# A change to a kernel

A Trainium2 kernel in raw Bass. Each change is traced through the code before it is run; then its result is given, and at the end why.

## The inputs

From the reference program:

~~~python
kernel_name = 'mk_adaln_d1_jaxref_r8_2e1a45'
~~~

The reference program's inputs, by name, type and shape:

~~~text
L0_attn_hidden_states: float32 [1, 1024, 512]
L0_attn_w_qkv: float32 [512, 6144]
L0_attn_w_o: float32 [4096, 512]
L0_ffn_gate_qweight: int32 [64, 1376]
L0_ffn_gate_scales: float16 [4, 1376]
L0_ffn_gate_zeros: int32 [4, 172]
L0_ffn_up_qweight: int32 [64, 1376]
L0_ffn_up_scales: float16 [4, 1376]
L0_ffn_up_zeros: int32 [4, 172]
L0_ffn_down_qweight: int32 [172, 512]
L0_ffn_down_scales: float16 [11, 512]
L0_ffn_down_zeros: int32 [11, 64]
L0_c: float32 [1, 512]
L0_wmod: float32 [512, 3072]
~~~

## The kernel

This version passes the check below. Parts that the changes do not touch are left out, as marked.

~~~python
import numpy as np
import concourse.bass as bass
from concourse import mybir
F32 = mybir.dt.float32
F32R = mybir.dt.float32r
F16 = mybir.dt.float16
I32 = mybir.dt.int32
ALU = mybir.AluOpType
ACT = mybir.ActivationFunctionType
P = 128
S = 1024
H = 512
NH, NKV, D = 32, 8, 128
G = NH // NKV
NT = S // P
KT = H // P
HALF = 512
INTER = 1376
PACK = 8
NC_FULL, C_LAST = INTER // P, INTER % P
NCH = NC_FULL + 1
# ... lines 22 to 24 left out
PAIRS = NKV // 2
UNITS = 2 * NT
BLOCKS = NT * (NT + 1)
A, B = 0, 1
USES = ([("k", A, 0), ("v", A, 0), ("v", B, 0)] + [("q", A, g) for g in range(G)]
        + [("q", A, g) for g in range(G)] + [("q", B, g) for g in range(G)] + [("k", B, 0)]
# ... lines 31 to 36 stand in the diff
FILL = {}
for _i in range(G):
    FILL[(A, _i)] = [(0, ("q", A, _i, 1), USE_QA1 + _i)]
    FILL[(A, G + _i)] = [(0, ("q", B, _i, 0), USE_QB0 + _i)]
    FILL[(B, _i)] = [(0, ("q", B, _i, 1), USE_QB1 + _i)]
FILL[(A, NT - 1)] += [(1, ("k", B, 0, 0), USE_KB), (2, ("k", B, 0, 1), USE_KB)]
GROUPS = HEAD_GROUPS + [f[1] for hd in range(2) for i in range(NT) for f in FILL.get((hd, i), [])]
NG = len(GROUPS)
# ... lines 45 to 51 left out
def group_index(kind, hd, n, half):
    return GROUPS.index((kind, hd, n, half))
def block_index(hd, i, s):
    return hd * (BLOCKS // 2) + i * (i + 1) // 2 + s
# ... lines 56 to 64 stand in the diff
    return (B, 0) if hd == A else None
def score_banks(i):
    n = (i + 1) * P
    return [max(256, min(n, 512))] + ([max(256, n - 512)] if n > 512 else [])
def build(nc, x_in, w_qkv, w_o, qw, sc, zr, c_in, w_mod, sqrt_dist, head_table, ident_in, shift_in, out):
    at = [((nc.sbuf_base if not callable(nc.sbuf_base) else nc.sbuf_base()) + 63) // 64 * 64]
    def place(name, shape, dtype, offset=None):
        size = int(np.prod(shape[1:])) * mybir.dt.size(dtype)
        where = at[0] if offset is None else offset
        if offset is None:
            at[0] += (size + 31) // 32 * 32
        return nc.alloc_sbuf_tensor_at(name, shape, dtype, offset=where)
    x = place("x", [P, NT, H], F32)
# ... lines 78 to 90 stand in the diff
    k_hi = place("k_hi", [P, S], F32R)
    k_lo = place("k_lo", [P, S], F32R)
# ... lines 93 to 105 stand in the diff
    sdist = place("sdist", [P, S], F32)
    gate_a = place("gate_a", [P, H], F32)
    table = place("table", [P, PAIRS, 3, 2, G], F32)
    consts = place("consts", [P, 3, 2, G], F32)
    low = place("low", [P, 2, G], F32)
    shift = place("shift", [P, 2, G], F32)
    rowsum = place("rowsum", [P, 2, G], F32)
# ... lines 113 to 154 stand in the diff
    sem = lambda name: nc.alloc_semaphore(name)
    waits_passed = sem("waits_passed")
    x_in_sem = [sem(f"x_loaded{t}") for t in range(NT)]
    c_loaded = sem("c_loaded")
    consts_loaded = sem("consts_loaded")
    mod_loaded = [sem(f"mod_loaded{m}") for m in range(6)]
    silu_step = sem("silu_step")
# ... lines 162 to 177 stand in the diff
    wo_loaded = sem("wo_loaded")
    wo_scaled = sem("wo_scaled")
    wo_hi_done = sem("wo_hi_done")
    wo_ready = sem("wo_ready")
    head_consts = sem("head_consts")
    proj_done = sem("proj_done")
    proj_hi = sem("proj_hi")
    proj_split = sem("proj_split")
    s_done = sem("s_done")
# ... lines 187 to 193 left out
    pt_split = sem("pt_split")
    pv_done = sem("pv_done")
    o_hi_done = sem("o_hi_done")
    o_split = sem("o_split")
    y_done = sem("y_done")
    x_added = sem("x_added")
# ... lines 200 to 219 left out
    def alone(eng):
        eng.sem_inc(waits_passed, 1)
    W3 = w_qkv.rearrange("(k p) n -> p k n", p=P)
    def use_columns(u, it):
        kind, hd, g = USES[u]
# ... lines 225 to 230 stand in the diff
        @block.sync
        def _(sp):
# ... lines 233 to 238 stand in the diff
                def load_wo(hd):
                    sp.wait_ge(wo_ready, (it * 2 + hd) * G + 1)
                    alone(sp)
                    rows = bass.ds(it * (2 * G * D) + hd * G * D, G * D)
                    sp.dma_start(wo_raw[:, :, :], w_o[rows, :].rearrange("(g p) n -> p g n", p=P)
                                 ).then_inc(wo_loaded, 16)
                for u in range(NU):
                    slot = u % RING
                    sp.wait_ge(w_ready, it * NU + (u + 1))
                    alone(sp)
                    sp.dma_start(w_raw[:, slot, :, :], W3[:, :, bass.ds(use_columns(u, it), P)]
                                 ).then_inc(w_loaded[slot], 16)
                    if u == 2:
# ... lines 252 to 259 stand in the diff
                alone(sp)
                for m in range(2):
# ... lines 262 to 270 left out
                    sp.dma_start(z4[:, par, m, :, 0:width // PACK],
                                 zr[m][:, bass.ds(c * (P // PACK), width // PACK)].unsqueeze(0)
                                 .to_broadcast([P, KT, width // PACK])).then_inc(gu_loaded[par], 16)
# ... lines 274 to 277 left out
            def load_down(c):
                par, rows = c % 2, (ROWS if c < NC_FULL else C_LAST // PACK)
                sp.dma_start(qd[0:rows * PACK, par, :],
                             qw[2][c * ROWS:c * ROWS + rows, :].unsqueeze(1).to_broadcast([rows, PACK, H])
                             ).then_inc(d_loaded[par], 16)
                sp.dma_start(sd[:, par, :], sc[2][c:c + 1, :].to_broadcast([P, H])
# ... lines 284 to 289 stand in the diff
                load_down(c)
            for t in range(NT):
                sp.wait_ge(fin_ready, t + 1)
                sp.dma_start(out[t * P:(t + 1) * P, :], fin[:, t % 2, :]).then_inc(out_stored[t % 2], 16)
            for i in range(2):
                sp.wait_ge(out_stored[i], 16 * (NT // 2))
# ... lines 296 to 301 stand in the diff
                    pool.tensor_tensor(wo_raw[:, g, :], wo_raw[:, g, :], gate_a[:, :], ALU.mult
                                       ).then_inc(wo_scaled, 1)
                def split_use(u):
                    slot = u % RING
                    pool.wait_ge(w_loaded[slot], it * (NU // RING * 16) + (u // RING + 1) * 16)
                    pool.wait_ge(proj_done, it * NG + (LAST_GROUP[u - RING] + 2 if u >= RING else 1))
                    alone(pool)
                    pool.tensor_scalar(w_hi[:, slot, :, :], w_raw[:, slot, :, :], 1.0, 1.0, ALU.mult, ALU.mult
                                       ).then_inc(w_hi_done, 1)
                    pool.wait_ge(w_hi_done, it * NU + (u + 1))
                    pool.tensor_tensor(w_lo[:, slot, :, :], w_raw[:, slot, :, :], r32(w_hi[:, slot, :, :]),
                                       ALU.subtract).then_inc(w_ready, 1)
                def normalise(hd, i, g):
                    pool.wait_ge(inv_ready, it * (UNITS * G) + ((hd * NT + i) * G + g + 1))
                    alone(pool)
# ... lines 317 to 340 stand in the diff
                                   wf[:, m, 0:KT * width].rearrange("p (k n) -> p k n", k=KT),
                                   r32(gu_hi[:, par, m, :, 0:width]), ALU.subtract).then_inc(wf_split, 1)
            def lo_activation(n, c, half, width):
                pool.wait_ge(act_hi, n + 1)
                tok = slice(half * HALF, (half + 1) * HALF)
                pool.tensor_tensor(t_lo[0:width, c, tok], act2[0:width, half, :], r32(t_hi[0:width, c, tok]),
                                   ALU.subtract).then_inc(act_split, 1)
# ... lines 348 to 358 left out
            for c in range(NCH):
                n = P if c < NC_FULL else C_LAST
                pool.wait_ge(wf_hi, 2 * NCH + c + 1)
                pool.tensor_tensor(d_lo[0:n, c % 2, :], wf[0:n, c % 2, :], r32(d_hi[0:n, c % 2, :]),
                                   ALU.subtract).then_inc(wf_split, 1)
        @block.scalar
# ... lines 365 to 387 stand in the diff
                    act.wait_ge(proj_done, it * NG + (G_i + 2))
                    bank = ps[:, G_i % 4 if G_i < len(HEAD_GROUPS) else M_BANK, :]
                    tok = slice(half * HALF, (half + 1) * HALF)
                    if kind == "q":
                        ins = nc.scalar.activation(q_hi[:, n, tok], bank, ACT.Copy,
                                                   scale=consts[:, 0, hd, n:n + 1])
                    elif kind == "k":
                        ins = nc.scalar.activation(k_hi[:, tok], bank, ACT.Copy)
                    else:
                        ins = nc.scalar.activation(v_hi[:, :, n, :],
                                                   bank[:, 0:2 * D].rearrange("p (a d) -> p a d", a=2), ACT.Copy)
                    ins.then_inc(proj_hi, 1)
                def exponential(hd, i, g):
                    n = (hd * NT + i) * G + g
                    act.wait_ge(shift_ready, it * (UNITS * G) + (n + 1))
                    rows = probs[:, i % 2, g, 0:(i + 1) * P]
                    nc.scalar.activation(rows, rows, ACT.Exp, scale=consts[:, 2, hd, g:g + 1],
                                         bias=shift[:, i % 2, g:g + 1],
# ... lines 406 to 409 left out
                for g in range(G):
                    exponential(A, 0, g)
                for hd in range(2):
# ... lines 413 to 424 stand in the diff
                            waiting = []
                            for slot, grp, _u in FILL.get((hd, i), []):
                                if slot == s:
                                    project_hi(*grp)
                            if nxt:
                                waiting = [g for g in range(G) if score_slots(hd, i)[g] == s]
                        for g in waiting:
                            exponential(*nxt, g)
                        if i == 0:
                            act.wait_ge(y_done, it * UNITS + hd * NT + 1)
                            for g in range(G):
                                act.wait_ge(wo_scaled, it * (2 * G) + (hd * G + g + 1))
# ... lines 437 to 446 stand in the diff
                    act.wait_ge(up_done, n // 2 * 2 - 2)
                nc.scalar.activation(gu_hi[:, par, m, :, 0:width],
                                     wf[:, m, 0:KT * width].rearrange("p (k n) -> p k n", k=KT), ACT.Copy
# ... lines 450 to 475 left out
            for t in range(NT):
# ... lines 477 to 479 left out
                nc.scalar.activation(o16[:, t % 2, :], ps[:, t, :], ACT.Copy).then_inc(o16_done, 1)
        @block.vector
        def _(dve):
            dve.sem_inc(wo_ready, 1)
            dve.sem_inc(proj_split, 1)
            dve.sem_inc(s_biased, 2)
            dve.sem_inc(pt_split, 2)
            dve.sem_inc(o_split, 1)
            dve.sem_inc(x_added, 1)
            dve.sem_inc(wf_ready, 4)
            dve.memset(eps_col[:, :], EPS).then_inc(silu_step, 1)
            dve.wait_ge(silu_exp, 1)
            dve.tensor_scalar(c_tmp[:, 1, :], c_tmp[:, 0, :], 1.0, None, ALU.add).then_inc(silu_step, 1)
            dve.wait_ge(silu_step, 2)
            dve.reciprocal(c_tmp[:, 2, :], c_tmp[:, 1, :]).then_inc(silu_step, 1)
            dve.wait_ge(silu_step, 3)
            dve.tensor_tensor(silu_c[:, :], c_col[:, :], c_tmp[:, 2, :], ALU.mult).then_inc(silu_step, 1)
# ... lines 497 to 557 stand in the diff
                    G_i = group_index(kind, hd, n, half)
                    dve.wait_ge(proj_hi, it * NG + (G_i + 1))
                    bank = ps[:, G_i % 4 if G_i < len(HEAD_GROUPS) else M_BANK, :]
                    tok = slice(half * HALF, (half + 1) * HALF)
                    if kind == "q":
                        ins = dve.scalar_tensor_tensor(out=q_lo[:, n, tok], in0=bank,
                                                       scalar=consts[:, 0, hd, n:n + 1],
                                                       in1=r32(q_hi[:, n, tok]), op0=ALU.mult, op1=ALU.subtract)
                    elif kind == "k":
                        ins = dve.tensor_tensor(k_lo[:, tok], bank, r32(k_hi[:, tok]), ALU.subtract)
                    else:
                        ins = dve.tensor_tensor(v_lo[:, :, n, :],
                                                bank[:, 0:2 * D].rearrange("p (a d) -> p a d", a=2),
                                                r32(v_hi[:, :, n, :]), ALU.subtract)
                    ins.then_inc(proj_split, 1)
                def bias_and_minimum(hd, i, g, blocks_before):
                    n = (hd * NT + i) * G + g
                    dve.wait_ge(s_done, it * (UNITS * G) + (n + 1))
                    dve.wait_ge(t_done, it * BLOCKS + (blocks_before + 1))
                    alone(dve)
                    w = (i + 1) * P
                    bank = 2 * (g % 2)
# ... lines 580 to 584 left out
                    dve.wait_ge(s_biased, it * (UNITS * G) + (n + 3))
                    dve.tensor_tensor(shift[:, i % 2, g:g + 1], low[:, i % 2, g:g + 1],
                                      consts[:, 1, hd, g:g + 1], ALU.mult).then_inc(shift_ready, 1)
                def invert(hd, i, g):
                    dve.wait_ge(exp_done, it * (UNITS * G) + ((hd * NT + i) * G + g + 1))
# ... lines 590 to 595 stand in the diff
                    "p a c h g -> p (a c) h g")).then_inc(head_consts, 1)
                dve.wait_ge(head_consts, it + 1)
                for grp in HEAD_GROUPS:
                    project_lo(*grp)
                for g in range(G):
                    bias_and_minimum(A, 0, g, 0)
                for g in range(G):
                    invert(A, 0, g)
                for hd in range(2):
# ... lines 605 to 616 stand in the diff
                            if nxt:
                                fresh = [g for g in range(G) if score_slots(hd, i)[g] == s]
                                for g in fresh:
                                    bias_and_minimum(*nxt, g, block_index(hd, i, 0))
# ... lines 621 to 629 left out
                        if i == 0:
                            for g in range(G):
                                dve.wait_ge(wo_hi_done, it * (2 * G) + (hd * G + g + 1))
                                ins = dve.tensor_tensor(wo_lo[:, g, :], wo_raw[:, g, :], r32(wo_hi[:, g, :]),
                                                        ALU.subtract)
                                ins.then_inc(wo_ready, 1)
                        n = hd * NT + i
                        dve.wait_ge(o_hi_done, it * UNITS + (n + 1))
                        dve.tensor_tensor(o_lo[:, :], ps[:, O_BANK, :], r32(o_hi[:, :]), ALU.subtract
# ... lines 639 to 648 stand in the diff
                n_dq[0] += 1
                dve.wait_ge(loaded, count)
                size = groups * width
                nv = nib[0:rows, 0:size].rearrange("p (k n) -> p k n", k=groups)
                zv = znib[0:rows, 0, 0:size]
# ... lines 654 to 680 left out
            def ffn_chunk(c, par, width, following):
                for half in range(2):
# ... lines 683 to 691 left out
                        dve.wait_ge(act_split, n - 1)
# ... lines 693 to 698 stand in the diff
                    dequantise_gu(c + 1, (c + 1) % 2, P if c + 1 < NC_FULL else C_LAST)
                ffn_chunk(c, c % 2, width, 0)
            for c in range(NCH):
                n = P if c < NC_FULL else C_LAST
                def free(c=c):
                    dve.wait_ge(wf_split, 2 * NCH + c - 1)
# ... lines 705 to 710 stand in the diff
                    dve.wait_ge(out_stored[t % 2], 16 * (t // 2))
                dve.tensor_tensor(fin[:, t % 2, :], o16[:, t % 2, :], gate_b[:, :], ALU.mult).then_inc(fin_step, 1)
                dve.wait_ge(fin_step, t + 1)
                dve.tensor_tensor(fin[:, t % 2, :], fin[:, t % 2, :], x[:, t, :], ALU.add).then_inc(fin_ready, 1)
        @block.tensor
# ... lines 716 to 722 stand in the diff
                    pe.matmul(out_ap, l_hi, r_hi, start=(n == 0), stop=False)
# ... lines 724 to 754 stand in the diff
                    in_head = G_i < len(HEAD_GROUPS)
                    if in_head and G_i < 4:
                        pe.wait_ge(s_biased, it * (UNITS * G) + (1 + G_i // 2))
                    elif in_head:
                        pe.wait_ge(proj_split, it * NG + (G_i - 4 + 2))
                    else:
                        pe.wait_ge(proj_split, it * NG + (G_i + 1))
                    bank = ps[:, G_i % 4 if in_head else M_BANK, :]
                    tok = slice(half * HALF, (half + 1) * HALF)
                    slot = use % RING
                    if kind == "v":
                        pe.wait_ge(w_ready, it * NU + (use + 2 + RING))
                        tt = slice(n * P, (n + 1) * P)
                        ins = products(bank[:, 0:2 * D],
                                       [(h_hi[:, k, tt], h_lo[:, k, tt], w_hi[:, slot:slot + 2, k, :],
                                         w_lo[:, slot:slot + 2, k, :]) for k in range(KT)])
                    else:
                        pe.wait_ge(w_ready, it * NU + (use + 1 + RING))
                        ins = products(bank, [(w_hi[:, slot, k, :], w_lo[:, slot, k, :], h_hi[:, k, tok],
                                               h_lo[:, k, tok]) for k in range(KT)])
                    ins.then_inc(proj_done, 1)
                def score(hd, i, g):
                    n = (hd * NT + i) * G + g
                    half = i // 4
# ... lines 779 to 784 left out
                    for b, width in enumerate(score_banks(i)):
                        keys = slice(b * 512, b * 512 + width)
                        ins = products(ps[:, 2 * (g % 2) + b, 0:width],
                                       [(q_hi[:, g, lo], q_lo[:, g, lo], k_hi[:, keys], k_lo[:, keys])])
                    ins.then_inc(s_done, 1)
                def transpose_block(hd, i, s):
                    b = block_index(hd, i, s)
                    pe.wait_ge(pt_split, it * BLOCKS + (b + 1))
                    for g in range(G):
                        if s == 0:
                            pe.wait_ge(normed, it * (UNITS * G) + ((hd * NT + i) * G + g + 1))
                        ins = pe.transpose(ps[:, T_BANK + b % 2, g * P:(g + 1) * P],
                                           probs[:, i % 2, g, s * P:(s + 1) * P], ident[:, :])
                    ins.then_inc(t_done, 1)
                def attend(hd, i, s):
                    b = block_index(hd, i, s)
                    pe.wait_ge(pt_split, it * BLOCKS + (b + 3))
# ... lines 802 to 808 stand in the diff
                    ins.then_inc(pv_done, 1)
                    return ins
                def output_product(n, groups_before):
                    pe.wait_ge(o_split, it * UNITS + (n + 2))
                    pe.wait_ge(wo_ready, it * (2 * G) + ((n // NT + 1) * G + 1))
                    pe.wait_ge(x_added, it * UNITS + (n + 1))
                    pe.wait_ge(proj_split, it * NG + (groups_before + 1))
                    cols = [slice(g * P, (g + 1) * P) for g in range(G)]
                    products(ps[:, M_BANK, :], [(o_hi[:, cols[g]], o_lo[:, cols[g]], wo_hi[:, g, :], wo_lo[:, g, :])
                                                for g in range(G)]).then_inc(y_done, 1)
# ... lines 819 to 823 left out
                for g in range(G):
                    score(A, 0, g)
                for hd in range(2):
# ... lines 827 to 833 stand in the diff
                                if slot == s:
                                    pe.wait_ge(x_added, it * UNITS + max(n, 1))
                                    project(*grp, use)
                                    done += 1
                            if nxt:
                                for g in range(G):
                                    if score_slots(hd, i)[g] == s:
# ... lines 841 to 858 stand in the diff
                        products(ps[0:width, 2 * (n % 4) + m, :],
                                 [(gu_hi[:, par, m, k, 0:width], gu_lo[:, par, m, k, 0:width],
                                   h_hi[:, k, tok], h_lo[:, k, tok]) for k in range(KT)]).then_inc(done, 1)
            pe.wait_ge(act_ready, 2 * NCH)
            pe.wait_ge(act_split, 2 * NCH)
            for c in range(NCH):
                rows, par = (P if c < NC_FULL else C_LAST), c % 2
                pe.wait_ge(wf_split, 2 * NCH + c + 1)
                for t in range(NT):
                    tok = slice(t * P, (t + 1) * P)
# ... lines 869 to 871 left out
                    ins = pe.matmul(ps[:, t, :], l2, r1, start=False, stop=(c == NCH - 1))
                    if c == NCH - 1:
                        ins.then_inc(y2_done, 1)
                if c < NCH - 1:
                    ins.then_inc(d_used, 1)
def kernel(**inputs):
# ... lines 878 to 896 left out
    shifts = _np.concatenate([_np.broadcast_to(4 * (p % PACK), (P, 1)),
# ... lines 898 to 916 left out
~~~

## The check

Each version is built for the chip and then run in the instruction-level simulator with its race detector on. The run must end, and the outputs must be finite and agree with the reference within bounds. A version can fail by a data race, a semaphore race, a deadlock, NaN or inf, wrong values, a read of memory that it has not written, or a refusal by the build. The simulator fills memory that was never written with NaN and refuses most reads of bytes that still belong to an earlier tile.

## Change 1, to the kernel above

~~~diff
--- before.py
+++ after.py
@@ -31,6 +31,9 @@
         + [("q", B, g) for g in range(G)])
 NU = len(USES)
 RING = 4
+LAG = 2
+LNF = 4
+PT = 3
 USE_QA1, USE_QB0, USE_KB, USE_QB1 = 7, 11, 15, 16
 HEAD_GROUPS = ([("k", A, 0, h) for h in range(2)] + [("v", A, t, 0) for t in range(NT)]
                + [("q", A, g, 0) for g in range(G)])
@@ -56,9 +59,13 @@
 def score_slots(hd, i):
     if hd == A and i == NT - 1:
         return [3, 4, 5, 6]
-    return {0: [0, 0, 1, 1], 1: [0, 0, 1, 2]}.get(i, [0, 1, 2, 3])
+    return {0: [0, 0, 1, 1], 1: [0, 0, 1, 2], 4: [0, 1, 3, 4], 5: [0, 1, 3, 4], 6: [0, 2, 3, 5]}.get(i, [0, 1, 2, 3])
 def wo_slot(hd, i):
-    return 3 if (hd, i) == (A, NT - 1) else 1
+    return i + 1
+def slots(i):
+    return range(i + 1 + LAG)
+def uses_of(unit):
+    return sorted({f[2] for f in FILL.get(unit, [])}) if unit else []
 def next_unit(hd, i):
     if i + 1 < NT:
         return hd, i + 1
@@ -78,13 +85,13 @@
     h_hi = place("h_hi", [P, KT, S], F32R)
     h_lo = place("h_lo", [P, KT, S], F32R)
     ident = place("ident", [P, P], F32)
-    gate_b = place("gate_b", [P, H], F32)
     mod_cols = place("mod_cols", [P, 4, KT], F32)
     stats = place("stats", [P, NT, 6], F32)
     moments = place("moments", [P, NT, 2], F32)
     std = place("std", [P, NT], F32)
     rstd = place("rstd", [P, NT], F32)
     eps_col = place("eps_col", [P, 1], F32)
+    silu_c = place("silu_c", [P, KT], F32)
     base = at[0]
     q_hi = place("q_hi", [P, G, S], F32R)
     q_lo = place("q_lo", [P, G, S], F32R)
@@ -93,13 +100,15 @@
     v_hi = place("v_hi", [P, 2, NT, D], F32R)
     v_lo = place("v_lo", [P, 2, NT, D], F32R)
     probs = place("probs", [P, 2, G, S], F32)
-    pt_hi = place("pt_hi", [P, 2, G * P], F32R)
-    pt_lo = place("pt_lo", [P, 2, G * P], F32R)
+    pt_hi = place("pt_hi", [P, PT, G * P], F32R)
+    pt_lo = place("pt_lo", [P, PT, G * P], F32R)
     o_hi = place("o_hi", [P, G * P], F32R)
     o_lo = place("o_lo", [P, G * P], F32R)
+    ring_at = at[0]
     w_raw = place("w_raw", [P, RING, KT, P], F32)
     w_hi = place("w_hi", [P, RING, KT, P], F32R)
     w_lo = place("w_lo", [P, RING, KT, P], F32R)
+    wo_raw_at = at[0]
     wo_raw = place("wo_raw", [P, G, H], F32)
     wo_hi = place("wo_hi", [P, G, H], F32R)
     wo_lo = place("wo_lo", [P, G, H], F32R)
@@ -113,42 +122,51 @@
     inv = place("inv", [P, 2, G], F32)
     assert at[0] <= (nc.sbuf_usable_end() if callable(nc.sbuf_usable_end) else nc.sbuf_usable_end), at[0]
     at[0] = base
-    wmod = place("wmod", [P, 6, KT, H], F32)
+    wmod = place("wmod", [P, 3, KT, H], F32)
     xn = place("xn", [P, 2, H], F32)
-    ln_f = place("ln_f", [P, 2, HALF], F32)
+    ln_f = place("ln_f", [P, LNF, HALF], F32)
     c_col = place("c_col", [P, KT], F32)
     c_tmp = place("c_tmp", [P, 3, KT], F32)
-    silu_c = place("silu_c", [P, KT], F32)
     silu_b = place("silu_b", [P, KT, P], F32)
-    g_tmp = place("g_tmp", [P, 2, 2, H], F32)
+    g_tmp = place("g_tmp", [P, 2, H], F32)
     at[0] = base
+    wmod2 = place("wmod2", [P, 3, KT, H], F32, base)
+    silu_b2 = place("silu_b2", [P, KT, P], F32, base + 3 * KT * H * 4)
     t_hi = place("t_hi", [P, NCH, S], F32R)
     t_lo = place("t_lo", [P, NCH, S], F32R)
-    xn2 = place("xn2", [P, 2, H], F32, base)
-    ln_f2 = place("ln_f2", [P, 2, HALF], F32, base + 2 * H * 4)
-    q4 = place("q4", [P, 2, 2, KT, P], I32)
+    ln_f2_at = at[0] - LNF * HALF * 4
+    ln_f2 = place("ln_f2", [P, LNF, HALF], F32, ln_f2_at)
+    xn2 = place("xn2", [P, 2, H], F32, ln_f2_at - 2 * H * 4)
+    gu_hi = place("gu_hi", [P, 2, 2, KT, P], F32R)
+    gu_lo = place("gu_lo", [P, 2, 2, KT, P], F32R)
+    assert at[0] <= ring_at
+    at[0] = ring_at
     s4 = place("s4", [P, 2, 2, KT, P], F16)
     z4 = place("z4", [P, 2, 2, KT, P // PACK], I32)
     nib = place("nib", [P, KT * P], I32)
     znib = place("znib", [P, 2, KT * P], I32)
     dif = place("dif", [P, KT * P], F32)
     wf = place("wf", [P, 2, KT * P], F32)
-    gu_hi = place("gu_hi", [P, 2, 2, KT, P], F32R)
-    gu_lo = place("gu_lo", [P, 2, 2, KT, P], F32R)
+    shifts = place("shifts", [P, 1 + PACK], I32)
     sig = place("sig", [P, HALF], F32)
     act1 = place("act1", [P, HALF], F32)
+    o16 = place("o16", [P, 2, H], F16)
+    assert at[0] <= wo_raw_at
+    at[0] = wo_raw_at
+    q4 = place("q4", [P, 2, 2, KT, P], I32)
     act2_at = at[0]
     act2 = place("act2", [P, 2, HALF], F32)
-    shifts = place("shifts", [P, 1 + PACK], I32)
     qd = place("qd", [P, 2, H], I32)
     sd = place("sd", [P, 2, H], F16)
     zd = place("zd", [P, 2, H // PACK], I32)
     d_hi = place("d_hi", [P, 2, H], F32R)
     d_lo = place("d_lo", [P, 2, H], F32R)
-    o16 = place("o16", [P, 2, H], F16)
+    gate_b = place("gate_b", [P, H], F32)
+    gate_size = place("gate_size", [P, H], F32)
     fin = place("fin", [P, 2, H], F32, act2_at)
     assert at[0] <= (nc.sbuf_usable_end() if callable(nc.sbuf_usable_end) else nc.sbuf_usable_end), at[0]
     ps = nc.alloc_psum_tensor("ps", [P, 8, 512], F32)
+    GATE_BANK = 3
     T_BANK, O_BANK, M_BANK = 4, 6, 7
     def r32(ap):
         return ap.bitcast(F32)
@@ -162,16 +180,19 @@
     silu_exp = sem("silu_exp")
     silu_ready = sem("silu_ready")
     mod_done = sem("mod_done")
-    mod_ready = sem("mod_ready")
+    cols_ready = sem("cols_ready")
+    gate_a_ready = sem("gate_a_ready")
+    gate_row = sem("gate_row")
     gate_step = sem("gate_step")
     stat_step = sem("stat_step")
     var_ready = sem("var_ready")
     std_ready = sem("std_ready")
     xn_ready = sem("xn_ready")
     xn_moved = sem("xn_moved")
-    ln_hi_done = sem("ln_hi_done")
-    ln_f_step = sem("ln_f_step")
-    h_ready = sem("h_ready")
+    ln_f_done = sem("ln_f_done")
+    h_hi_done = sem("h_hi_done")
+    h_lo_dve = sem("h_lo_dve")
+    h_lo_pool = sem("h_lo_pool")
     w_loaded = [sem(f"w_loaded{i}") for i in range(RING)]
     w_hi_done = sem("w_hi_done")
     w_ready = sem("w_ready")
@@ -225,6 +246,8 @@
         if kind == "q":
             return it * (2 * G * D) + (hd * G + g) * D
         return it * (2 * D) + (NH * D + (NKV * D if kind == "v" else 0) + hd * D)
+    def h_lo_done(n, k):
+        return (h_lo_pool if k % 2 else h_lo_dve), n * KT + k // 2 + 1
     LN_BANK = lambda half, f: half * KT + f
     block = nc.Block()
     with block:
@@ -233,6 +256,7 @@
             for t in range(NT):
                 sp.dma_start(x[:, t, :], x_in[t * P:(t + 1) * P, :]).then_inc(x_in_sem[t], 16)
             sp.dma_start(ident[:, :], ident_in).then_inc(consts_loaded, 16)
+            wm = w_mod.rearrange("(k p) (m n) -> p m k n", p=P, m=6)
             sp.dma_start(table[:, :, :, :, :], head_table).then_inc(consts_loaded, 16)
             sp.dma_start(sdist[:, :], sqrt_dist).then_inc(consts_loaded, 16)
             with sp.Fori(0, PAIRS) as it:
@@ -252,8 +276,11 @@
                         load_wo(A)
                     if u == USE_QA1 + G:
                         load_wo(B)
-            sp.wait_ge(x_added, PAIRS * UNITS + 1)
-            sp.wait_ge(y_done, PAIRS * UNITS + 1)
+            sp.wait_ge(s_done, PAIRS * UNITS * G)
+            for j, m in enumerate((4, 3, 5)):
+                sp.dma_start(wmod2[:, j, :, :], wm[:, m, :, :]).then_inc(mod_loaded[m], 16)
+            sp.wait_ge(proj_done, PAIRS * NG + 1)
+            sp.wait_ge(wo_ready, PAIRS * 2 * G + 1)
             sp.dma_start(shifts[:, :], shift_in).then_inc(shifts_loaded, 16)
             def load_gu(c, par, width, count):
                 sp.wait_ge(wf_ready, count)
@@ -284,6 +311,7 @@
                              ).then_inc(d_loaded[par], 16)
                 sp.dma_start(zd[:, par, :], zr[2][c:c + 1, :].to_broadcast([P, H // PACK])
                              ).then_inc(d_loaded[par], 16)
+            sp.wait_ge(x_added, PAIRS * UNITS + 1)
             for c in range(NCH):
                 if c >= 2:
                     sp.wait_ge(wf_ready, 4 + 2 * NCH + (c - 1))
@@ -296,6 +324,13 @@
         @block.gpsimd
         def _(pool):
             pool.sem_inc(w_ready, RING)
+            def layer_norm(n, ln_f):
+                for k in range(1, 2 * KT, 2):
+                    tok, f = slice(k // KT * HALF, (k // KT + 1) * HALF), k % KT
+                    pool.wait_ge(h_hi_done, n * 2 * KT + k + 1)
+                    pool.tensor_tensor(h_lo[:, f, tok], ln_f[:, k % LNF, :], r32(h_hi[:, f, tok]),
+                                       ALU.subtract).then_inc(h_lo_pool, 1)
+            layer_norm(0, ln_f)
             with pool.Fori(0, PAIRS) as it:
                 def scale_wo(hd, g):
                     pool.wait_ge(wo_loaded, it * 32 + (hd + 1) * 16)
@@ -317,24 +352,26 @@
                     rows = probs[:, i % 2, g, 0:(i + 1) * P]
                     pool.tensor_scalar(rows, rows, inv[:, i % 2, g:g + 1], 1.0, ALU.mult, ALU.mult
                                        ).then_inc(normed, 1)
-                for u in range(USE_QA1):
+                for u in range(RING):
                     split_use(u)
-                pool.wait_ge(mod_ready, 2)
+                pool.wait_ge(gate_a_ready, 1)
                 for g in range(G):
                     scale_wo(A, g)
-                split_use(USE_QA1)
+                for u in range(RING, USE_QA1 + 2):
+                    split_use(u)
                 for g in range(G):
                     normalise(A, 0, g)
                 for hd in range(2):
                     for i in range(NT):
                         nxt = next_unit(hd, i)
                         if nxt:
-                            for u in sorted({f[2] for f in FILL.get(nxt, [])}):
-                                split_use(u)
                             for g in range(G):
                                 normalise(*nxt, g)
+                            for u in uses_of(next_unit(*nxt)):
+                                split_use(u)
                         if hd == A and i >= G:
                             scale_wo(B, i - G)
+            layer_norm(1, ln_f2)
             def lo_weights(n, m, par, width):
                 pool.wait_ge(wf_hi, n + 1)
                 pool.tensor_tensor(gu_lo[:, par, m, :, 0:width],
@@ -365,23 +402,24 @@
         def _(act):
             act.dma_start(c_col[:, :], c_in).then_inc(c_loaded, 16)
             wm = w_mod.rearrange("(k p) (m n) -> p m k n", p=P, m=6)
-            for m in (1, 0, 2, 4, 3, 5):
-                act.dma_start(wmod[:, m, :, :], wm[:, m, :, :]).then_inc(mod_loaded[m], 16)
+            for j, m in enumerate((1, 0, 2)):
+                act.dma_start(wmod[:, j, :, :], wm[:, m, :, :]).then_inc(mod_loaded[m], 16)
             act.wait_ge(c_loaded, 16)
             nc.scalar.activation(c_tmp[:, 0, :], c_col[:, :], ACT.Exp, scale=-1.0).then_inc(silu_exp, 1)
-            def layer_norm(n, scale_col, bias_col):
+            def layer_norm(n, scale_col, bias_col, ln_f):
                 act.wait_ge(var_ready, n + 1)
                 nc.scalar.activation(std[:, :], moments[:, :, 1], ACT.Sqrt, bias=eps_col[:, 0:1]
                                      ).then_inc(std_ready, 1)
-                for half in range(2):
+                act.wait_ge(cols_ready, n + 1)
+                for k in range(2 * KT):
+                    half, f = k // KT, k % KT
                     act.wait_ge(xn_moved, n * NT + (half + 1) * (NT // 2))
-                    for f in range(KT):
-                        nc.scalar.activation(h_hi[:, f, half * HALF:(half + 1) * HALF],
-                                             ps[:, LN_BANK(half, f), :], ACT.Identity,
-                                             scale=mod_cols[:, scale_col, f:f + 1],
-                                             bias=mod_cols[:, bias_col, f:f + 1]).then_inc(ln_hi_done, 1)
-            act.wait_ge(mod_ready, 1)
-            layer_norm(0, 0, 1)
+                    if k >= LNF:
+                        act.wait_ge(*h_lo_done(n, k - LNF))
+                    nc.scalar.activation(ln_f[:, k % LNF, :], ps[:, LN_BANK(half, f), :], ACT.Identity,
+                                         scale=mod_cols[:, scale_col, f:f + 1],
+                                         bias=mod_cols[:, bias_col, f:f + 1]).then_inc(ln_f_done, 1)
+            layer_norm(0, 0, 1, ln_f)
             with act.Fori(0, PAIRS) as it:
                 def project_hi(kind, hd, n, half):
                     G_i = group_index(kind, hd, n, half)
@@ -413,12 +451,12 @@
                     for i in range(NT):
                         nxt = next_unit(hd, i)
                         waiting = []
-                        for s in range(i + 2):
+                        for s in slots(i):
                             if s <= i:
                                 b = block_index(hd, i, s)
                                 act.wait_ge(t_done, it * BLOCKS + (b + 2))
                                 act.wait_ge(pv_done, it * BLOCKS + (b + 1))
-                                nc.scalar.activation(pt_hi[:, b % 2, :], ps[:, T_BANK + b % 2, :], ACT.Copy
+                                nc.scalar.activation(pt_hi[:, b % PT, :], ps[:, T_BANK + b % 2, :], ACT.Copy
                                                      ).then_inc(pt_hi_done, 1)
                             for g in waiting:
                                 exponential(*nxt, g)
@@ -437,10 +475,10 @@
                                 nc.scalar.activation(wo_hi[:, g, :], wo_raw[:, g, :], ACT.Copy
                                                      ).then_inc(wo_hi_done, 1)
                         n = hd * NT + i
-                        act.wait_ge(pv_done, it * BLOCKS + (block_index(hd, i, i) + 3))
+                        act.wait_ge(pv_done, it * BLOCKS + (block_index(hd, i, i) + 1 + PT))
                         act.wait_ge(y_done, it * UNITS + (n + 1))
                         nc.scalar.activation(o_hi[:, :], ps[:, O_BANK, :], ACT.Copy).then_inc(o_hi_done, 1)
-            layer_norm(1, 2, 3)
+            layer_norm(1, 2, 3, ln_f2)
             def hi_weights(n, m, par, width):
                 act.wait_ge(wf_ready, n + 5)
                 if n >= 4:
@@ -497,61 +535,63 @@
             dve.wait_ge(silu_step, 4)
             dve.tensor_copy(silu_b[:, :, :], silu_c[:, :].unsqueeze(2).to_broadcast([P, KT, P])
                             ).then_inc(silu_ready, 1)
-            def statistics(n):
+            def statistics(t):
+                dve.bn_stats(stats[:, t, :], x[:, t, :]).then_inc(stat_step, 1)
+            def aggregate(count):
+                dve.wait_ge(stat_step, count)
                 for t in range(NT):
-                    if n == 0:
-                        dve.wait_ge(x_in_sem[t], 16)
-                    dve.bn_stats(stats[:, t, :], x[:, t, :]).then_inc(stat_step, 1)
-                for t in range(NT):
-                    dve.wait_ge(stat_step, n * (2 * NT + 1) + NT)
-                    ins = dve.bn_aggr(moments[:, t, :], stats[:, t, :])
-                    ins.then_inc(stat_step, 1)
-                dve.wait_ge(stat_step, n * (2 * NT + 1) + 2 * NT)
+                    dve.bn_aggr(moments[:, t, :], stats[:, t, :]).then_inc(stat_step, 1)
+                dve.wait_ge(stat_step, count + NT)
                 dve.sem_inc(var_ready, 1)
-            def layer_norm(n, scale_col, bias_col, xn, ln_f):
-                dve.wait_ge(std_ready, n + 1)
-                dve.reciprocal(rstd[:, :], std[:, :]).then_inc(stat_step, 1)
-                dve.wait_ge(stat_step, (n + 1) * (2 * NT + 1))
-                for t in range(NT):
+            def clamp(gate, size, value, count):
+                dve.scalar_tensor_tensor(out=size, in0=value, scalar=-1.0, in1=value, op0=ALU.mult, op1=ALU.max
+                                         ).then_inc(gate_step, 1)
+                dve.wait_ge(gate_step, count + 1)
+                dve.tensor_scalar(size, size, 0.25, None, ALU.max).then_inc(gate_step, 1)
+                dve.tensor_scalar(value, value, 0.0, 2.0, ALU.is_ge, ALU.mult).then_inc(gate_step, 1)
+                dve.wait_ge(gate_step, count + 3)
+                dve.scalar_tensor_tensor(out=gate, in0=value, scalar=-1.0, in1=size, op0=ALU.add,
+                                         op1=ALU.mult).then_inc(gate_step, 1)
+            def normalise_rows(n, half, xn):
+                for t in range(half * 4, half * 4 + 4):
                     if t >= 2:
                         dve.wait_ge(xn_moved, n * NT + t - 1)
                     dve.tensor_scalar(xn[:, t % 2, :], x[:, t, :], moments[:, t, 0:1], rstd[:, t:t + 1],
                                       ALU.subtract, ALU.mult).then_inc(xn_ready, 1)
-                for half in range(2):
-                    for f in range(KT):
-                        k = half * KT + f
-                        dve.wait_ge(ln_hi_done, n * 2 * KT + k + 1)
-                        if k >= 2:
-                            dve.wait_ge(h_ready, n * 2 * KT + k - 1)
-                        dve.tensor_scalar(ln_f[:, k % 2, :], ps[:, LN_BANK(half, f), :],
-                                          mod_cols[:, scale_col, f:f + 1], mod_cols[:, bias_col, f:f + 1],
-                                          ALU.mult, ALU.add).then_inc(ln_f_step, 1)
-                        tok = slice(half * HALF, (half + 1) * HALF)
-                        dve.wait_ge(ln_f_step, n * 2 * KT + k + 1)
-                        dve.tensor_tensor(h_lo[:, f, tok], ln_f[:, k % 2, :], r32(h_hi[:, f, tok]),
-                                          ALU.subtract).then_inc(h_ready, 1)
-            statistics(0)
+            def split_rows(n, half, ln_f):
+                tok = slice(half * HALF, (half + 1) * HALF)
+                for f in range(KT):
+                    k = half * KT + f
+                    dve.wait_ge(ln_f_done, n * 2 * KT + k + 1)
+                    dve.tensor_copy(h_hi[:, f, tok], ln_f[:, k % LNF, :]).then_inc(h_hi_done, 1)
+                    if k % 2 == 0:
+                        dve.wait_ge(h_hi_done, n * 2 * KT + k + 1)
+                        dve.tensor_tensor(h_lo[:, f, tok], ln_f[:, k % LNF, :], r32(h_hi[:, f, tok]),
+                                          ALU.subtract).then_inc(h_lo_dve, 1)
+            def inverse_std(n, count):
+                dve.wait_ge(std_ready, n + 1)
+                dve.reciprocal(rstd[:, :], std[:, :]).then_inc(stat_step, 1)
+                dve.wait_ge(stat_step, count)
+            for t in range(NT):
+                dve.wait_ge(x_in_sem[t], 16)
+                statistics(t)
+            aggregate(NT)
+            inverse_std(0, 2 * NT + 1)
+            normalise_rows(0, 0, xn)
             dve.wait_ge(mod_done, 1)
-            dve.tensor_scalar(mod_cols[:, 0, :], ps[:, 0, 0:KT], 1.0, None, ALU.add).then_inc(gate_step, 1)
-            dve.tensor_copy(mod_cols[:, 1, :], ps[:, 0, KT:2 * KT]).then_inc(gate_step, 1)
-            dve.tensor_scalar(mod_cols[:, 2, :], ps[:, 0, 2 * KT:3 * KT], 1.0, None, ALU.add).then_inc(gate_step, 1)
-            dve.tensor_copy(mod_cols[:, 3, :], ps[:, 0, 3 * KT:4 * KT]).then_inc(gate_step, 1)
-            for m, gate in enumerate((gate_a, gate_b)):
-                at_start = 4 + 5 * m
-                value, size = g_tmp[:, m, 0, :], g_tmp[:, m, 1, :]
-                dve.tensor_copy(value, ps[:, 1 + m, :]).then_inc(gate_step, 1)
-                dve.wait_ge(gate_step, at_start + 1)
-                dve.scalar_tensor_tensor(out=size, in0=value, scalar=-1.0, in1=value, op0=ALU.mult, op1=ALU.max
-                                         ).then_inc(gate_step, 1)
-                dve.wait_ge(gate_step, at_start + 2)
-                dve.tensor_scalar(size, size, 0.25, None, ALU.max).then_inc(gate_step, 1)
-                dve.tensor_scalar(value, value, 0.0, 2.0, ALU.is_ge, ALU.mult).then_inc(gate_step, 1)
-                dve.wait_ge(gate_step, at_start + 4)
-                dve.scalar_tensor_tensor(out=gate[:, :], in0=value, scalar=-1.0, in1=size, op0=ALU.add,
-                                         op1=ALU.mult).then_inc(gate_step, 1)
-            dve.wait_ge(gate_step, 14)
-            dve.sem_inc(mod_ready, 2)
-            layer_norm(0, 0, 1, xn, ln_f)
+            dve.tensor_scalar(mod_cols[:, 0, :], ps[:, 4, 0:KT], 1.0, None, ALU.add).then_inc(gate_step, 1)
+            dve.tensor_copy(mod_cols[:, 1, :], ps[:, 4, KT:2 * KT]).then_inc(gate_step, 1)
+            dve.wait_ge(gate_step, 2)
+            dve.sem_inc(cols_ready, 1)
+            normalise_rows(0, 1, xn)
+            split_rows(0, 0, ln_f)
+            split_rows(0, 1, ln_f)
+            dve.wait_ge(mod_done, 2)
+            dve.tensor_copy(g_tmp[:, 0, :], ps[:, GATE_BANK, :]).then_inc(gate_row, 1)
+            dve.wait_ge(gate_row, 1)
+            clamp(gate_a[:, :], g_tmp[:, 1, :], g_tmp[:, 0, :], 2)
+            dve.wait_ge(gate_step, 6)
+            dve.sem_inc(gate_a_ready, 1)
             dve.wait_ge(consts_loaded, 48)
             with dve.Fori(0, PAIRS) as it:
                 def project_lo(kind, hd, n, half):
@@ -590,6 +630,9 @@
                     dve.reciprocal(inv[:, i % 2, g:g + 1], rowsum[:, i % 2, g:g + 1]).then_inc(inv_ready, 1)
                 def add_product(n):
                     i = n % NT
+                    if n > NT:
+                        dve.wait_ge(x_added, it * UNITS + (n + 1))
+                        statistics(i - 1)
                     dve.wait_ge(y_done, it * UNITS + (n + 2))
                     dve.tensor_tensor(x[:, i, :], ps[:, M_BANK, :], x[:, i, :], ALU.add).then_inc(x_added, 1)
                 dve.tensor_copy(consts[:, :, :, :], table[:, bass.ds(it, 1), :, :, :].rearrange(
@@ -605,12 +648,12 @@
                     for i in range(NT):
                         nxt = next_unit(hd, i)
                         waiting, exps = [], []
-                        for s in range(i + 2):
+                        for s in slots(i):
                             if s <= i:
                                 b = block_index(hd, i, s)
                                 dve.wait_ge(pt_hi_done, it * BLOCKS + (b + 1))
-                                dve.tensor_tensor(pt_lo[:, b % 2, :], ps[:, T_BANK + b % 2, :],
-                                                  r32(pt_hi[:, b % 2, :]), ALU.subtract).then_inc(pt_split, 1)
+                                dve.tensor_tensor(pt_lo[:, b % PT, :], ps[:, T_BANK + b % 2, :],
+                                                  r32(pt_hi[:, b % PT, :]), ALU.subtract).then_inc(pt_split, 1)
                             for slot, grp, _u in FILL.get((hd, i), []):
                                 if slot == s:
                                     project_lo(*grp)
@@ -639,10 +682,23 @@
                                           ).then_inc(o_split, 1)
                 add_product(UNITS - 1)
             dve.wait_ge(x_added, PAIRS * UNITS + 1)
-            statistics(1)
-            layer_norm(1, 2, 3, xn2, ln_f2)
+            statistics(NT - 1)
+            total = 2 * NT + 1 + PAIRS * (NT - 1) + 1
+            aggregate(total)
+            inverse_std(1, total + NT + 1)
+            dve.tensor_copy(silu_b2[:, :, :], silu_c[:, :].unsqueeze(2).to_broadcast([P, KT, P])
+                            ).then_inc(silu_ready, 1)
+            normalise_rows(1, 0, xn2)
+            dve.wait_ge(mod_done, 3)
+            dve.tensor_scalar(mod_cols[:, 2, :], ps[:, T_BANK, 0:KT], 1.0, None, ALU.add).then_inc(gate_step, 1)
+            dve.tensor_copy(mod_cols[:, 3, :], ps[:, T_BANK, KT:2 * KT]).then_inc(gate_step, 1)
+            dve.wait_ge(gate_step, 8)
+            dve.sem_inc(cols_ready, 1)
+            dve.wait_ge(mod_done, 4)
+            dve.tensor_copy(gate_b[:, :], ps[:, T_BANK + 1, :]).then_inc(gate_row, 1)
+            normalise_rows(1, 1, xn2)
+            split_rows(1, 0, ln_f2)
             dve.wait_ge(shifts_loaded, 16)
-            steps = [0]
             def dequantise(n, q, z, s, w, groups, rows, loaded, count, buffer_free):
                 width = q.shape[-1]
                 k = n_dq[0]
@@ -693,6 +749,7 @@
                     dve.tensor_tensor(act2[0:width, half, :], ps[0:width, 2 * (n % 4) + 1, :],
                                       act1[0:width, :], ALU.mult).then_inc(act_ready, 1)
             dequantise_gu(0, 0, P)
+            split_rows(1, 1, ln_f2)
             for c in range(NCH):
                 width = P if c < NC_FULL else C_LAST
                 if c + 1 < NCH:
@@ -705,6 +762,8 @@
                 dequantise(2 * NCH + c, qd[0:n, c % 2, :].unsqueeze(1), zd[0:n, c % 2, :].unsqueeze(1),
                            sd[0:n, c % 2, :].unsqueeze(1), wf[:, c % 2, :], 1, n, d_loaded[c % 2],
                            (c // 2 + 1) * 48, free)
+            clamp(gate_b[:, :], gate_size[:, :], gate_b[:, :], 8)
+            dve.wait_ge(gate_step, 12)
             for t in range(NT):
                 dve.wait_ge(o16_done, t + 1)
                 if t >= 2:
@@ -716,7 +775,7 @@
         def _(pe):
             pe.sem_inc(proj_done, 1)
             pe.sem_inc(t_done, 1)
-            pe.sem_inc(pv_done, 2)
+            pe.sem_inc(pv_done, PT)
             pe.sem_inc(y_done, 1)
             def products(out_ap, terms, done=None):
                 for n, (l_hi, l_lo, r_hi, r_lo) in enumerate(terms):
@@ -724,31 +783,41 @@
                     pe.matmul(out_ap, l_hi, r_lo, start=False, stop=False)
                     ins = pe.matmul(out_ap, l_lo, r_hi, start=False, stop=(n == len(terms) - 1))
                 return ins
-            pe.wait_ge(silu_ready, 1)
-            for j, m in enumerate((1, 0, 4, 3)):
-                pe.wait_ge(mod_loaded[m], 16)
-                for f in range(KT):
-                    for k in range(KT):
-                        pe.matmul(ps[:, 0, j * KT + f:j * KT + f + 1], wmod[:, m, k, f * P:(f + 1) * P],
-                                  silu_c[:, k:k + 1], start=(k == 0), stop=(k == KT - 1))
-            for j, m in enumerate((2, 5)):
+            def modulation_columns(w, which, bank):
+                for j, m in enumerate(which):
+                    pe.wait_ge(mod_loaded[m], 16)
+                    for f in range(KT):
+                        for k in range(KT):
+                            ins = pe.matmul(ps[:, bank, j * KT + f:j * KT + f + 1], w[:, j, k, f * P:(f + 1) * P],
+                                            silu_c[:, k:k + 1], start=(k == 0), stop=(k == KT - 1))
+                ins.then_inc(mod_done, 1)
+            def modulation_rows(w, m, bank, silu_b):
                 pe.wait_ge(mod_loaded[m], 16)
                 for k in range(KT):
-                    ins = pe.matmul(ps[:, 1 + j, :], silu_b[:, k, :], wmod[:, m, k, :],
+                    ins = pe.matmul(ps[:, bank, :], silu_b[:, k, :], w[:, 2, k, :],
                                     start=(k == 0), stop=(k == KT - 1))
-            ins.then_inc(mod_done, 1)
-            def layer_norm(n, xn):
-                for t in range(NT):
+                ins.then_inc(mod_done, 1)
+            def transpose_rows(n, half, xn):
+                for t in range(half * 4, half * 4 + 4):
                     pe.wait_ge(xn_ready, n * NT + t + 1)
                     for f in range(KT):
                         c = (t % 4) * P
-                        ins = pe.transpose(ps[:, LN_BANK(t // 4, f), c:c + P], xn[:, t % 2, f * P:(f + 1) * P],
+                        ins = pe.transpose(ps[:, LN_BANK(half, f), c:c + P], xn[:, t % 2, f * P:(f + 1) * P],
                                            ident[:, :])
                     ins.then_inc(xn_moved, 1)
+            def wait_h(n, half):
+                for k in (half * KT + KT - 2, half * KT + KT - 1):
+                    pe.wait_ge(*h_lo_done(n, k))
+            pe.wait_ge(silu_ready, 1)
+            modulation_columns(wmod, (1, 0), 4)
             pe.wait_ge(consts_loaded, 48)
-            pe.wait_ge(mod_ready, 2)
-            layer_norm(0, xn)
-            pe.wait_ge(h_ready, 2 * KT)
+            transpose_rows(0, 0, xn)
+            pe.wait_ge(cols_ready, 1)
+            transpose_rows(0, 1, xn)
+            wait_h(0, 0)
+            modulation_rows(wmod, 2, GATE_BANK, silu_b)
+            wait_h(0, 1)
+            pe.wait_ge(gate_row, 1)
             with pe.Fori(0, PAIRS) as it:
                 def project(kind, hd, n, half, use):
                     G_i = group_index(kind, hd, n, half)
@@ -802,7 +871,7 @@
                     if s == 0:
                         pe.wait_ge(o_split, it * UNITS + (hd * NT + i + 1))
                     o, v1, v2 = ps[:, O_BANK, :], v_hi[:, hd, s, :], v_lo[:, hd, s, :]
-                    p1, p2 = pt_hi[:, b % 2, :], pt_lo[:, b % 2, :]
+                    p1, p2 = pt_hi[:, b % PT, :], pt_lo[:, b % PT, :]
                     pe.matmul(o, v1, p1, start=(s == 0), stop=False)
                     pe.matmul(o, v1, p2, start=False, stop=False)
                     ins = pe.matmul(o, v2, p1, start=False, stop=(s == i))
@@ -827,7 +896,7 @@
                     for i in range(NT):
                         n = hd * NT + i
                         nxt = next_unit(hd, i)
-                        for s in range(i + 2):
+                        for s in slots(i):
                             if s <= i:
                                 transpose_block(hd, i, s)
                             for slot, grp, use in FILL.get((hd, i), []):
@@ -841,18 +910,25 @@
                                         score(*nxt, g)
                             if s == wo_slot(hd, i) and n > 0:
                                 output_product(n - 1, done)
-                            if s >= 1:
-                                attend(hd, i, s - 1)
+                            if s >= LAG:
+                                attend(hd, i, s - LAG)
                 output_product(UNITS - 1, done)
-            pe.wait_ge(x_added, PAIRS * UNITS + 1)
-            layer_norm(1, xn2)
-            pe.wait_ge(h_ready, 4 * KT)
+            pe.wait_ge(pt_split, PAIRS * BLOCKS + 2)
+            modulation_columns(wmod2, (4, 3), T_BANK)
+            transpose_rows(1, 0, xn2)
+            pe.wait_ge(silu_ready, 2)
+            modulation_rows(wmod2, 5, T_BANK + 1, silu_b2)
+            pe.wait_ge(cols_ready, 2)
+            pe.wait_ge(gate_row, 2)
+            transpose_rows(1, 1, xn2)
             for c in range(NCH):
                 width, par = (P if c < NC_FULL else C_LAST), c % 2
                 pe.wait_ge(wf_split, 2 * c + 2)
                 for half in range(2):
                     n = 2 * c + half
                     tok = slice(half * HALF, (half + 1) * HALF)
+                    if c == 0:
+                        wait_h(1, half)
                     if n >= 4:
                         pe.wait_ge(act_ready, n - 3)
                     for m, done in ((0, gate_done), (1, up_done)):
~~~

### Trace

1. The hunks, in order.
- Constants `LAG = 2`, `LNF = 4`, `PT = 3`; new `score_slots`, `wo_slot`, `slots`, `uses_of`.
- SBUF layout: `silu_c` becomes persistent, `pt_hi/lo` get three slots, `wmod` shrinks to three matrices, and `wmod2`, `silu_b2`, `ln_f2`, `xn2` overlay the attention buffers. FFN buffers move to `ring_at` and `wo_raw_at`, `gate_b` among them.
- Semaphores: `cols_ready`, `gate_a_ready`, `gate_row`, `ln_f_done`, `h_hi_done`, `h_lo_dve`, `h_lo_pool`.
- Sync: `wmod2` loads after `s_done`; `shifts` after `proj_done` and `wo_ready`; down loads after `x_added`.
- Pool: odd-k `h_lo`, and a new order of splits and normalises. Scalar: `ln_f`. Vector: statistics split up, `clamp` for `gate_b` late. Tensor: modulation in two parts, lag 2.

2. Sizes per partition. `q_hi`, `q_lo` take 16384 B each (G = 4, S = 1024), `k_hi/lo` 4096 each, `v_hi/lo` 2·8·128·4 = 8192 each: 57344. `probs` 2·4·1024·4 = 32768, giving 90112. `pt_hi/lo` 3·2048 = 6144 each: 102400. `o_hi/lo` 2048 each: `ring_at` = base+106496. Ring: w_raw, w_hi, w_lo 8192 each, so `wo_raw_at` = base+131072. The wo buffers take 8192 each, to base+155648. Then sdist 4096, gate_a 2048, table 4·3·2·4·4 = 384, and small ones: about base+162400.
Before base: x 16384, h_hi and h_lo 16384 each, ident 512, small: about 50200. The total is near 212600 plus the SBUF base, and 208 KiB is 212992 B. That is close, so it is added in bytes.

3. Pre-base: x 8·512·4 = 16384; h_hi 16384; h_lo 16384; ident 512; mod_cols 64; stats 192; moments 64; std 32; rstd 32; eps 32; silu_c 32: 50112, if no unseen buffer stands there. Post-base: 155648+4096+2048 = 161792; table 384; consts 96; low, shift, rowsum, inv 32 each = 128: 162400. Total 212512, under 212992 by 480, if the base is zero and the limit is 208 KiB. The old kernel had gate_b (+2048), no silu_c (−32), and two pt slots (−4096): 210432. The growth is 2080 B. Whether the usable end is exactly 208 KiB is not printed. The sum fits the Trainium skill's approximate usable size, in which 16 KiB of the 224 goes to the descriptor scratch.

4. Overlay sums. t_hi: NCH = 11, 11·4096 = 45056, t_lo the same: 90112. gu_hi and gu_lo 2·2·4·128·4 = 8192 each: 106496 = `ring_at`, so the assert holds exactly. Ring area: s4 4096; z4 2·2·4·16·4 = 1024; nib 2048; znib 4096; dif 2048; wf 4096; shifts 36→64; sig 2048; act1 2048; o16 2048: 23616 ≤ 24576. Third area from 131072: q4 8192; act2 4096; qd 4096; sd 2048; zd 512; d_hi 4096; d_lo 4096; gate_b 2048; gate_size 2048: 31232, ending 162304 < 162400. Both asserts hold. `fin` lies on act2, 4096. LN phase 0: wmod 24576, xn 4096, ln_f 8192, small, silu_b 2048, g_tmp 4096: to about base+43100.

5. Phase 0 overlay against attention. Could a first attention write hit live LN data? Base+24576 to 43100 lies in q_lo, k_hi, k_lo and v_hi; wmod lies in q_hi and q_lo. First writes: k_hi (base+32768..36863) by Scalar after `proj_done`. PE enters the loop after `wait_h(0,1)` and `gate_row` 1, so all ln_f reads and wmod reads are over. ln_f is 28672..36864; c_col, c_tmp, silu_b follow to about 39200; g_tmp about 39200..43300. k_lo is 36864..40960, v_hi 40960..49152. k_lo is written by Vector, after `clamp` on the same queue and `gate_step` 6. v_hi is written by Scalar after PE's projections. Does it race with Vector's clamp on g_tmp? g_tmp: c_col 36864..36896, c_tmp 3·KT·4 = 48→64, to 36960; silu_b 2048 to 39008; g_tmp to 43104. g_tmp[:,1] is 41056..43104, overlapping v_hi 40960... v_hi for head A, n=0 is written at 40960..41472 after the V projection. PE's wait for `proj_done` group 2: `G_i < 4` waits `s_biased` 1+G_i//2, which the preamble's sem_inc of 2 meets. Scalar's hi copies for groups 0 and 1 wait only `proj_done`, and the V copy may use `bank 2`. Is Scalar ordered after the clamp's size use? `project_hi` waits only on `proj_done` as printed.

6. The question of step 5, followed. PE starts after `gate_row` 1, which is the copy ahead of the clamp. Three of the clamp's four instructions use size = g_tmp[:,1], and all four run after. Against them: is `w_ready` for the V use gated by the clamp? Pool's order is split_use 0..3 (RING), before `gate_a_ready`. Use 0 is k, uses 1 and 2 are v. All splits 0..3 precede `pool.wait_ge(gate_a_ready, 1)`. The V projection waits `w_ready >= use+2+RING` = 1+2+4 = 7, that is three splits, independent of the clamp. `split_use(0)` waits `proj_done >= 1`, preset. So PE can produce group 2 (V tile 0) with no edge from the clamp, and Scalar writes v_hi[:, :, 0, :] (both heads: 40960..41472 and 45056..45568) over g_tmp size 41056..43104. k_hi copies come first but wait only on PE.

7. Other edges. PE groups 4 and up wait `proj_split >= G_i-4+2`, so group 4 (V tile 2) waits `proj_split` 2, one actual split, by Vector after the clamp. Groups 0 to 3 need none. Groups 2 and 3 are V tiles 0 and 1, written at 40960..41472 and 41472..41984. Scalar's groups 2 and 3: are lines 366-387 hiding a wait? The hunk and printed text for `project_hi` show `group_index` then `act.wait_ge(proj_done, ...)` with nothing between beyond the Fori context. The scalar preamble after `layer_norm(0, ...)` has no wait for `gate_a_ready` or `gate_step`. Vector waits `consts_loaded` 48 on its own queue only.
In the old code g_tmp was covered by `mod_ready` 2, given after `gate_step` 14 and awaited by Pool and PE.

8. Does the clamp really reach those bytes without order? `clamp(gate_a[:, :], g_tmp[:, 1, :], g_tmp[:, 0, :], 2)`: the size write and later size reads against Scalar's v_hi writes of groups 2 and 3. Offsets again: wmod 3·4·512·4 = 24576; xn 2·512·4 = 4096 → 28672; ln_f 4·512·4 = 8192 → 36864; c_col 16→32 → 36896; c_tmp 48→64 → 36960; silu_b 2048 → 39008; g_tmp 39008..43104. v_hi starts at 16384·2+4096·2 = 40960. The overlap stands. g_tmp[:, 0] is 39008..41056, overlapping v_hi 40960..41056 too, and k_lo, which is Vector's own later write. In Vector's order, the last Vector-to-PE edge before group 2 is `gate_row`, incremented before the clamp.

9. Remaining places, briefly. pt ring: the `pv_done` preset 3 with Scalar waiting b+1 frees slot b%3 after attend b−3; the T bank b%2 waits `pt_split` b+1, with preset 2. `wo_slot` i+1 lies within `slots(i)` = i+3 trips. The x_added waits of `statistics(i-1)` at n>NT count correctly: 7 per pair, matching `PAIRS*(NT-1)`. `wmod2` on q_hi/q_lo after the last `s_done` is safe, since scores are their last readers. The modulation rows at bank 3 during LN 0 sit after `wait_h(0,0)`, and k=3 was read before its `ln_f_done`. `q4` on the wo buffers waits `wo_ready`, while wo_hi/lo are read by output products of head B i=0, done before `x_added`; `proj_done`'s last group comes after that product, so order holds there.

10. Forecast. Space is tight but sums under the limit. The unordered pair is Vector's clamp on g_tmp and Scalar's first two v_hi copies; timing would usually separate them, but the detector looks for ordering edges, and the printed lines give none. A data race is expected first.

Verdict before the run: it fails with a data race (chance of passing: 22 in 100).

### Result

The version passed the check.

## Why change 1 passed

A near version was refused by the build:

~~~text
AssertionError: SBUF tensor o16_118 at offset=228928 size=2048 overflows SBUF (230976 > 229376)
  line 989, in kernel: build(nc, *args)
  line 165, in build: o16 = place("o16", [P, 2, H], F16)
  line 83, in place: return nc.alloc_sbuf_tensor_at(name, shape, dtype, offset=where)
~~~

From that version to this one (the hunks that bear on the fault; 4 others are left out):

~~~diff
--- before.py
+++ after.py
@@ -151,4 +151,5 @@
     sig = place("sig", [P, HALF], F32)
     act1 = place("act1", [P, HALF], F32)
+    o16 = place("o16", [P, 2, H], F16)
     assert at[0] <= wo_raw_at
     at[0] = wo_raw_at
@@ -163,5 +164,4 @@
     gate_b = place("gate_b", [P, H], F32)
     gate_size = place("gate_size", [P, H], F32)
-    o16 = place("o16", [P, 2, H], F16)
     fin = place("fin", [P, 2, H], F32, act2_at)
     assert at[0] <= (nc.sbuf_usable_end() if callable(nc.sbuf_usable_end) else nc.sbuf_usable_end), at[0]
~~~

The tightest place is SBUF space. The deciding rule is the message's: an allocation may not pass 229376 bytes.

In the near version `o16` came after `gate_size`. The third area takes 31232 bytes from `wo_raw_at`, itself base+131072, so `o16` starts at base+162304. The message puts that at 228928, so base is 66624. Adding 2048 gives 230976, which is 1600 over.

Here `o16` follows `act1` in the ring area. That area becomes 21568+2048 = 23616 bytes of 24576, and `assert at[0] <= wo_raw_at` holds. The third area ends at 228928. The attention layout ends highest, at 66624+162400 = 229024, with at most 352 bytes left.

The near version's refusal came before any simulation, so its `statistics` was not run. In this version the counts close: 17 in the first norm, 7 per pair, one last `bn_stats`, then `aggregate(total)`.

The detector reported nothing between `clamp(gate_a...)` and Scalar's first `v_hi` copies. Whether an edge orders them cannot be read from the printed code: lines 406 to 409, where Scalar's loop calls `project_hi` for the head groups, are left out. A wait there on `head_consts` would be such an edge, since Vector raises it after the clamp and Scalar's q copies read `consts`. That is inferred, and the chip is not run.

The trace in hindsight. Step 10 turned a possible overlap into the expected first failure. Recounted, `g_tmp[:, 1, :]` is base+41056 to 43104 and `v_hi` starts at base+40960, so the bytes do overlap. Presets `s_biased` 2 and `w_ready` 4 let group 2 run without an edge from the clamp. That shows only that PE has no such edge. Step 7 asked about hidden waits inside `project_hi` but passed over lines 406 to 409, left out around its calls, and steps 8 and 10 then took the pair as unordered. Asking how Scalar is ordered after Vector's write of `consts`, which it reads, would have pointed to `head_consts` and lowered the certainty.

Steps 2 and 3 used 208 KiB and a zero SBUF base. The message's limit is 229376 with base at 66624, so at most 352 bytes remain, not 480. The skill page's figure of about 208 KiB agrees only if the scratch lies below the SBUF base.

Step 9 skipped `gate_b` at base+158208 to 160256, over `sdist` and `gate_a`. Its write follows `dve.wait_ge(x_added, PAIRS * UNITS + 1)`, which comes after the final output product, and that needs all scaled weights. Step 9 is also wrong about `q4`: its 8192 bytes cover `wo_raw` alone, so `wo_ready` is the wait that matters. `wo_hi` and `wo_lo` are read by every output product up to the last, not only by that of head B, i=0, and the down loads that overlay them wait for the last `x_added`.

To carry over. When buffers are overlaid in several areas, add each area's end in bytes and compare the highest with the allocator's limit. When a gate that covered a scratch buffer is split, list which engines' later writes to those bytes still wait for it, and keep an edge that is not printed apart from one that is missing.
